# A change to a kernel

A Trainium2 kernel in Tile. Each change is traced through the code before it is run; then its result is given, and at the end why.

## The reference

~~~python
import numpy as np
import jax
import jax.numpy as jnp
def _softmax(x, axis=-1):
    return jax.nn.softmax(x, axis=axis)
def _gelu(x):
    return jax.nn.gelu(x, approximate=True)
def _silu(x):
    return jax.nn.silu(x)
def _sigmoid(x):
    return jax.nn.sigmoid(x)
def _layernorm(x, axis=-1, eps=1e-5):
    m = jnp.mean(x, axis=axis, keepdims=True)
    v = jnp.var(x, axis=axis, keepdims=True)
    return (x - m) / jnp.sqrt(v + eps)
def _scatter_add(tgt, idx, src, axis=0):
    return tgt.at[idx].add(src)
def _segment_sum(src, seg, n):
    return jax.ops.segment_sum(src, seg, n)
kernel_name = 'mk_rec_standalone_d1_rec_9f20fc'
def setup_inputs(seed: int = 0):
    np.random.seed(seed)
    _w = jnp.asarray
    def _rec_inputs():
        import jax
        import jax.numpy as jnp
        _rk = jax.random.key(seed)
        r_sparse_embedding = -9.29491e-06 + 0.100016 * jax.random.normal(jax.random.fold_in(_rk, 1), (1024, 39, 64), jnp.float32)
        return r_sparse_embedding
    r_sparse_embedding = _rec_inputs()
    def _L0_rec_setup():
        import jax, jax.numpy as jnp
        import numpy as np
        B, F, E = (2048, 39, 64)
        HID = [64, 64, 64]
        def _cin_layer(Xk, X0, W, b):
            O = W.shape[0]
            Hk, Fdim = (Xk.shape[1], X0.shape[1])
            Wr = W.reshape(O, Hk, Fdim)
            return jnp.einsum('bhe,bfe,ohf->boe', Xk, X0, Wr) + b[None, :, None]
        key = jax.random.key(seed)
        ks = jax.random.split(key, 10)
        x = jax.random.normal(ks[0], (B, F, E), dtype=jnp.float32) * 0.1
        in0, in12 = (F * F, F * HID[0])
        W0 = jax.random.normal(ks[1], (HID[0], in0), dtype=jnp.float32) * 0.02
        b0 = jnp.zeros((HID[0],), dtype=jnp.float32)
        W1 = jax.random.normal(ks[2], (HID[1], in12), dtype=jnp.float32) * 0.02
        b1 = jnp.zeros((HID[1],), dtype=jnp.float32)
        W2 = jax.random.normal(ks[3], (HID[2], in12), dtype=jnp.float32) * 0.02
        b2 = jnp.zeros((HID[2],), dtype=jnp.float32)
        fc_w = jax.random.normal(ks[4], (1, sum(HID)), dtype=jnp.float32) * 0.05
        fc_b = jnp.zeros((1,), dtype=jnp.float32)
        return {'sparse_embedding': x, 'W0': W0, 'b0': b0, 'W1': W1, 'b1': b1, 'W2': W2, 'b2': b2, 'fc_w': fc_w, 'fc_b': fc_b}
    _L0_rec_all = _L0_rec_setup()
    _L0_rec_in = {k: v for k, v in _L0_rec_all.items() if k in ('W0', 'b0', 'W1', 'b1', 'W2', 'b2', 'fc_w', 'fc_b', )}
    del _L0_rec_all
    return {
        "r_sparse_embedding": r_sparse_embedding,
        "L0_rec_W0": _L0_rec_in["W0"],
        "L0_rec_b0": _L0_rec_in["b0"],
        "L0_rec_W1": _L0_rec_in["W1"],
        "L0_rec_b1": _L0_rec_in["b1"],
        "L0_rec_W2": _L0_rec_in["W2"],
        "L0_rec_b2": _L0_rec_in["b2"],
        "L0_rec_fc_w": _L0_rec_in["fc_w"],
        "L0_rec_fc_b": _L0_rec_in["fc_b"],
    }
def reference(r_sparse_embedding, L0_rec_W0, L0_rec_b0, L0_rec_W1, L0_rec_b1, L0_rec_W2, L0_rec_b2, L0_rec_fc_w, L0_rec_fc_b):
    import jax
    import jax.numpy as jnp
    def _L0_rec_ref(sparse_embedding, W0, b0, W1, b1, W2, b2, fc_w, fc_b):
        import jax, jax.numpy as jnp
        import numpy as np
        B, F, E = (2048, 39, 64)
        HID = [64, 64, 64]
        def _cin_layer(Xk, X0, W, b):
            O = W.shape[0]
            Hk, Fdim = (Xk.shape[1], X0.shape[1])
            Wr = W.reshape(O, Hk, Fdim)
            return jnp.einsum('bhe,bfe,ohf->boe', Xk, X0, Wr) + b[None, :, None]
        X0 = sparse_embedding
        Xk = X0
        outs = []
        for W, b in ((W0, b0), (W1, b1), (W2, b2)):
            Xk = _cin_layer(Xk, X0, W, b)
            outs.append(Xk.sum(axis=-1))
        cin_output = jnp.concatenate(outs, axis=-1)
        return cin_output @ fc_w.T + fc_b
    y = _L0_rec_ref(r_sparse_embedding, L0_rec_W0, L0_rec_b0, L0_rec_W1, L0_rec_b1, L0_rec_W2, L0_rec_b2, L0_rec_fc_w, L0_rec_fc_b)
    return y
~~~

## The kernel

This version passes the check below. Parts that the changes do not touch are left out, as marked.

~~~python
from contextlib import ExitStack
import concourse.bass as bass
import concourse.tile as tile
from concourse import mybir
from concourse._compat import with_exitstack
F32 = mybir.dt.float32
I32 = mybir.dt.int32
AF = mybir.ActivationFunctionType
ALU = mybir.AluOpType
AX = mybir.AxisListType
B, F, E, H = 1024, 39, 64, 64
FH = F * H
FT = F + 1
NG = 3
K = NG * F
NX = 128 - K
NT = 5
STEP = (0, 2, 2, 3, 1)
BASE = (0, 35, 11, 1, 17)
OFFSET = (0, 1, 3, 2, -1)
ONLY = 9
PAIRS = ((0, 1), (0, 2), (3, 1), (3, 2), (0, 4), (3, 4))
NPAIR = len(PAIRS)
SQUARE = 32
NCHUNK = NPAIR + 2
MM = 512
SUB = 1024
BLK = 2048
NA = 10
NQ = NA // 2
NW = 3
NF = F // NW
BB = BLK // E
SB = SUB // E
NBLK = B // BB
NTAB = 3
NY = 3
TILES = 4
ROWS = 128 // TILES
NPART = NBLK // 2
WHOLE = (0, 1, NPART - 1)
SHIFT = (0, 1, 2, 3, 7, 11, 15, 19)
NK, NG5 = 4, 5
REST = F - ROWS
LEFT = len(SHIFT)
RIGHT = LEFT + 1
NSLOT = RIGHT + NG5
ODD = NK * NG5 + NK
LINEAR = ODD + 1
NTURN = (LINEAR + TILES) // TILES
YB = B // 4
U_STEPS = ((10, -29), (20, -8), (23, -2), (25, -36), (28, 32))
V_STEPS = ((0, -3), (20, 6), (25, 33), (28, -35), (31, -39))
def label(i, row):
    if row < K:
        return (row % F + BASE[i] + STEP[i] * (row // F)) % F
    e = row - K
    if i == NT - 1 and e < ONLY:
        return F
    return 3 * e + (e >= ONLY) + (e > ONLY) + OFFSET[i]
def small_labels(r):
    u = 4 + r + 2 * min(r, 23) + sum(by for at, by in U_STEPS if r >= at)
    return u, u + sum(by for at, by in V_STEPS if r >= at)
# ... lines 64 to 70 left out
    runs = []
# ... lines 72 to 90 left out
RUNS = [
    split([(label(i, row), label(k, row)) for row in range(128)], _taken) for i, k in PAIRS
]
RUNS.append(split([small_labels(r) for r in range(SQUARE)], _taken))
RUNS.append(split([(small_labels(r)[0], F) for r in range(SQUARE)], _taken))
# ... lines 96 to 98 left out
def cin_kernel(ctx: ExitStack, tc: tile.TileContext, x, w0t, b0, w1, b1, w2, b2, fc_w, fc_b, out):
    nc = tc.nc
    PSUM = bass.MemoryType.PSUM
    DRAM = bass.MemoryType.DRAM
    const = ctx.enter_context(tc.tile_pool(name="const", bufs=1))
    dram = ctx.enter_context(tc.tile_pool(name="dram", bufs=1, space=DRAM))
    prods = ctx.enter_context(tc.tile_pool(name="prods", bufs=4))
    psum = ctx.enter_context(tc.tile_pool(name="psum", bufs=8, space=PSUM))
    ctx.enter_context(tc.manual_schedule())
    xv = x.rearrange("b f e -> f b e")
    xd = [dram.tile([2 * FT, BLK], F32, name=f"xd{k}") for k in range(NTAB)]
    xh = [dram.tile([F, SUB], F32, name=f"xh{k}") for k in range(2)]
    def bank(name):
        return psum.tile([128, MM], F32, name=name, tag="po")
    def load(n, engine=nc.sync):
        first = n % 2 * FT
        engine.dma_start(
            xd[n // 2 % NTAB][first : first + F].rearrange("f (b e) -> f b e", e=E),
            xv[:, n * BB : (n + 1) * BB, :],
        )
    def gather_rows(dst, table, k):
        nc.gpsimd.indirect_dma_start(
            dst, None, table, bass.IndirectOffsetOnAxis(ap=lists[:, k : k + 1], axis=0)
        )
    def tiles_of(n):
        return rt[(n + (n // 2 == NPART - 1)) % 2]
    def roll(n, tiles=range(NT)):
        for i in tiles:
            k = n % 2 * NT + i
            gather_rows(tiles_of(n)[:, i], xd[n // 2 % NTAB][: FT if k < NT else 2 * FT], k)
    def roll_small(n):
        table = xd[n // 2 % NTAB].rearrange("f (t c) -> (f t) c", c=SUB)
        for k, dst in enumerate((ut, vt)):
            gather_rows(dst[n // 2 % 2], table, 2 * NT + k)
    wa = const.tile([128, NCHUNK, 3 * H], F32, name="wa")
    columns = const.tile([128, 3], F32, name="columns")
    v2 = const.tile([128, 128], F32, name="v2")
    v2v = v2.rearrange("p (low s b) -> p low s b", s=2, b=32)
    twice = const.tile([128, H, 2], F32, name="twice")
    b2s = const.tile([H, 1], F32, name="b2s")
    b1s = const.tile([128, 1], F32, name="b1s")
    b0s = const.tile([128, 1], F32, name="b0s")
    fc0s = columns[:, 1:2]
    fcb = const.tile([NY * 32, 1], F32, name="fcb")
    wfin = const.tile([H + F, 1], F32, name="wfin")
    kfin = const.tile([NY * 32, 1], F32, name="kfin")
    lists = const.tile([128, 2 * NT + 2], I32, name="lists")
    seat = const.tile([128, 1], F32, name="seat")
    place = const.tile([128, 1], I32, name="place")
    narrow = const.tile([128, NSLOT], I32, name="narrow")
    rt = [const.tile([128, NT, BLK], F32, name=f"r{k}") for k in range(2)]
    ut = [const.tile([128, SUB], F32, name=f"u{k}") for k in range(2)]
    vt = [const.tile([128, SUB], F32, name=f"v{k}") for k in range(2)]
    ones = const.tile([16, 2, 128], F32, name="ones")
    ones1 = const.tile([16, 2, 128], F32, name="ones1")
    both = const.tile([128, F * FT], F32, name="both")
    pairs = const.tile([128, NCHUNK, 128], F32, name="pairs")
    unit = const.tile([128, 128], F32, name="unit")
    def product(n, c, cols=slice(0, BLK), p=None):
        if p is None:
            p = prods.tile([128, BLK], F32, name="p", tag="p")
        if c < NPAIR:
            i, k = PAIRS[c]
            r = tiles_of(n)
            nc.vector.tensor_tensor(p[:, cols], r[:, i, cols], r[:, k, cols], ALU.mult)
        else:
            nc.vector.tensor_tensor(p[:, 0:SUB], ut[n // 2 % 2], vt[n // 2 % 2], ALU.mult)
        return p
    prep = tc.tile_pool(name="prep", bufs=1)
    with prep as prep:
        w2s = prep.tile([128, FH // 2], F32, name="w2s")
        w1s = prep.tile([128, FH // 2], F32, name="w1s")
        w0s = prep.tile([NW * F, NF * H], F32, name="w0s")
        flat = prep.tile([128, 4, NA, 32], F32, name="flat")
        fcrow = prep.tile([1, 3 * H], F32, name="fcrow")
        fcrow2 = prep.tile([1, 2, H, 2], F32, name="fcrow2")
        fc2 = prep.tile([128, H], F32, name="fc2")
        warm = prep.tile([1, 1], F32, name="warm")
        apart = prep.tile([128, 128], I32, name="apart")
        shifts = prep.tile([128, 3, NT], F32, name="shifts")
        steps_at = prep.tile([128, 2, 5], F32, name="steps_at")
        steps_by = prep.tile([128, 2, 5], F32, name="steps_by")
        lane = prep.tile([128, 1], I32, name="lane")
        parity = prep.tile([128, 2], I32, name="parity")
        mask = prep.tile([128, 2], F32, name="mask")
        nc.vector.memset(ones, 1.0)
        nc.vector.memset(fc2, 0.0)
        nc.vector.memset(v2, 0.0)
        nc.vector.memset(warm, 0.0)
        nc.vector.memset(wfin[0:H], 1.0)
        nc.sync.dma_start(fcrow, fc_w)
        def load_half(k):
            nc.scalar.dma_start(
                xh[k].rearrange("f (b e) -> b f e", e=E), x[k * SB : (k + 1) * SB]
            )
# ... lines 194 to 197 left out
        load_half(1)
        nc.gpsimd.iota(place, pattern=[[0, 1]], base=0, channel_multiplier=1)
        nc.gpsimd.iota(apart, pattern=[[1, 128]], base=0, channel_multiplier=-1)
        nc.scalar.copy(warm, warm)
        nc.scalar.copy(
            pairs.rearrange("p c n -> p (c n)"),
            nc.const_aps.tensor(0.0, (128, NCHUNK * 128), F32),
        )
        pv = [bank("pv") for _ in range(2)]
# ... lines 207 to 209 left out
        small = bank("small")
        def spin(n=1, cols=MM // 2):
            for _ in range(n):
                nc.tensor.matmul(
                    idle[:, 0:cols],
                    nc.const_aps.tensor(1.0, (128, 128), F32),
                    nc.const_aps.tensor(1.0, (128, cols), F32),
                    start=True,
                    stop=True,
                )
        spin()
        tmp = prep.tile([128, 16], F32, name="tmp")
        wide = prep.tile([128, 5, NT], F32, name="wide")
        fields_of = prep.tile([128, NT], F32, name="fields_of")
        used = [0]
        def new():
            used[0] += 1
            return tmp[:, used[0] - 1 : used[0]]
        def step(x, at, by, out=None):
            out = new() if out is None else out
            nc.vector.tensor_scalar(out, x, at, by, ALU.is_ge, ALU.mult)
            return out
        def fused(out, x, scalar, y, op0, op1):
            nc.vector.scalar_tensor_tensor(out, x, scalar, y, op0, op1)
        row, j, f0, late, v, extra = (new() for _ in range(6))
        nc.vector.tensor_scalar(parity[:, 1:2], place, 1, None, ALU.bitwise_and)
        nc.gpsimd.tensor_copy(mask[:, 1:2], parity[:, 1:2])
        nc.gpsimd.tensor_scalar(mask[:, 0:1], mask[:, 1:2], -1.0, 1.0, ALU.mult, ALU.add)
        for i in range(NT):
            at = OFFSET[i] - 3 * K + (0 if i < NT - 1 else -F)
            for k, by in enumerate((STEP[i], BASE[i], at)):
                nc.gpsimd.memset(shifts[:, k, i : i + 1], float(by))
        one = ones[0:1, 0, 0:1]
        def double(dst, src):
            for s in range(2):
                nc.gpsimd.tensor_copy(dst[:, :, s], src)
        def turn(dst, row):
            nc.tensor.matmul(dst, row, one, start=True, stop=True)
        def turn_row(h, at, row, k):
            turn(small[h : h + H, at : at + 1], row[:, k * H : k * H + H])
        def turn_twice(at, row, k):
            turn(small[:, at : at + 1], row[:, k].rearrange("p h s -> p (h s)"))
        double(fcrow2[:, 1], fcrow[:, 2 * H : 3 * H])
        double(fcrow2[:, 0], fcrow[:, H : 2 * H])
        for k, series in enumerate((U_STEPS, V_STEPS)):
            for i, (at, by) in enumerate(series):
                nc.gpsimd.memset(steps_at[:, k, i : i + 1], float(at))
                nc.gpsimd.memset(steps_by[:, k, i : i + 1], float(by))
        bothv = both.rearrange("p (a b) -> p a b", b=FT)
        nc.gpsimd.memset(bothv[0:H, :, F], 0.0)
        for h in (0, H):
            turn_row(h, 1, fcrow, 0)
        for at, k in ((0, 1), (6, 0)):
            turn_twice(at, fcrow2, k)
        turn_row(0, 2, fcrow, 2)
        spin(1, MM // 4)
        nc.vector.tensor_copy(row, place)
        step(row, F, 1.0, j)
        step(row, K + ONLY, 1.0, late)
        fused(j, row, 2.0 * F, j, ALU.is_ge, ALU.add)
        fused(v, row, float(K + ONLY + 1), late, ALU.is_ge, ALU.add)
        step(row, K, 1.0, extra)
        fused(f0, j, -float(F), row, ALU.mult, ALU.add)
        fused(v, row, 3.0, v, ALU.mult, ALU.add)
        nc.vector.tensor_scalar(wide[:, 0], shifts[:, 1], f0, None, ALU.add)
        nc.vector.tensor_scalar(wide[:, 3], shifts[:, 2], v, None, ALU.add)
        fused(wide[:, 1], shifts[:, 0], j, wide[:, 0], ALU.mult, ALU.add)
        nc.vector.tensor_scalar(
            wide[:, 3, NT - 1 : NT], wide[:, 3, NT - 1 : NT], late, float(F), ALU.mult, ALU.add
        )
        nc.vector.tensor_scalar(fc2[:, 0::32], mask, small[:, 0:1], None, ALU.mult)
        step(wide[:, 1], F, -float(F), wide[:, 2])
        nc.vector.tensor_tensor(wide[:, 1], wide[:, 1], wide[:, 2], ALU.add)
        nc.vector.tensor_tensor(wide[:, 4], wide[:, 3], wide[:, 1], ALU.subtract)
        fused(fields_of, wide[:, 4], extra, wide[:, 1], ALU.mult, ALU.add)
        nc.vector.tensor_copy(lists[:, 0:NT], fields_of)
        nc.vector.tensor_scalar(lists[:, NT : 2 * NT], fields_of, float(FT), None, ALU.add)
        def fill_ones(k, engine, src):
            engine.dma_start(xd[k][F::FT].rearrange("r (p c) -> p r c", c=128), src)
        fill_ones(0, nc.gpsimd, ones)
        nc.vector.tensor_scalar(unit, apart, 0, None, ALU.is_equal)
        for h in (0, H):
            rows = slice(h, h + H)
# ... lines 293 to 296 left out
        both_of = prep.tile([128, 2], F32, name="both_of")
        jumps = prep.tile([128, 2], F32, name="jumps")
# ... lines 299 to 312 left out
        blocks = prep.tile([128, 2, 320], F32, name="blocks")
# ... lines 314 to 325 left out
        def turn_w0(k):
            n = min(128, NF * H - k * 128)
            nc.tensor.transpose(
                pw[k // 4][0:n, k % 4 * NW * F : (k % 4 + 1) * NW * F],
                w0s[:, k * 128 : k * 128 + n],
                unit[0 : NW * F, 0 : NW * F],
            )
# ... lines 333 to 343 left out
        def spread_v2(u, lo, n):
            rows = slice(H * u, H * u + H)
            nc.tensor.matmul(
                pv[u][:, 0:n],
                twice[rows].rearrange("p h s -> p (h s)"),
                column[rows, lo : lo + n],
                start=True,
                stop=True,
            )
# ... lines 353 to 356 left out
        for u, at, low, lo, n in ((0, 0, 1, 0, 20), (1, 0, 1, 20, 12), (1, 12, 0, 0, 7)):
# ... lines 358 to 402 left out
        for k, a in groups:
            new = NA * k - a
            rows = slice(NA * k, a + NA)
            copy = nc.scalar.copy if k < 3 else nc.vector.tensor_copy
            copy(bothv[H:128, rows, 0:32], flat[H:128, k, new:])
            if k > 1:
                first = slice(0, 3) if k == 2 else slice(k, k + 1)
                nc.scalar.copy(
                    bothv[H:128, NA * first.start : rows.stop, 32:FT].rearrange(
                        "h (k a) b -> h k a b", k=first.stop - first.start
# ... lines 413 to 415 left out
        first = [prods.tile([128, BLK], F32, name="p", tag="p") for _ in range(3)]
    def weight_rows(c):
        for at, n, a, b, sa, sb in RUNS[c]:
            out = pairs[:, c, at : at + n]
            def diagonal(p, q, sp, sq):
                at, by = p * FT + q, sp * FT + sq
                return both[:, at : at + by * (n - 1) + 1 : by]
            if b == F or a == b:
                nc.scalar.copy(out, diagonal(a, b, sa, sb))
            else:
                nc.vector.tensor_tensor(
                    out, diagonal(a, b, sa, sb), diagonal(b, a, sb, sa), ALU.add
                )
    def spread(c):
        for n in (SQUARE, 2 * SQUARE):
            nc.scalar.copy(pairs[:, c, n : 2 * n], pairs[:, c, 0:n])
    turned = []
    def weight_turn(c):
        place = len(turned) % 4 * 128
        if not place:
            tr = bank("tr")
        else:
            tr = turned[-1]
        turned.append(tr)
        nc.tensor.transpose(tr[:, place : place + 128], pairs[:, c], unit)
        nc.scalar.copy(wa[:, c, 0 : 2 * H], tr[:, place : place + 2 * H])
        nc.scalar.copy(wa[:, c, 2 * H :], tr[:, place : place + H])
    work = ctx.enter_context(tc.tile_pool(name="work", bufs=2))
    late = ctx.enter_context(tc.tile_pool(name="late", bufs=1))
    wc = late.tile([128, NTURN, 2 * H], F32, name="wc")
    wn = late.tile([128, TILES, NTURN, 2 * H], F32, name="wn")
    shift_of = late.tile([128, NSLOT], F32, name="shift_of")
    slot_of = late.tile([128, NSLOT], F32, name="slot_of")
    wrap_of = late.tile([128, NSLOT], F32, name="wrap_of")
    lane_of = late.tile([128, 1], I32, name="lane_of")
    scratch = late.tile([128, 4], F32, name="scratch")
    sums = const.tile([H + F, B], F32, name="sums")
    po, g = {}, {}
    def open_block(n):
        if n not in po:
            po[n] = [bank("po") for _ in range(BLK // MM)]
    def multiply(n, c, p, quarters=range(BLK // MM)):
        open_block(n)
        for m in quarters:
            side = m % 2 * H
            nc.tensor.matmul(
                po[n][m],
                wa[:, c, side : side + 2 * H],
                p[:, bass.ts(m, MM)],
                start=n % 2 == 0 and c == 0,
                stop=n % 2 == 1 and c == NPAIR - 1,
            )
    def join(n, p):
        open_block(n + 1)
        def tiles(t, side):
            rows = slice(SQUARE * t, SQUARE * t + SQUARE)
            return rows, po[n + t // 2][2 * t % 4 + side]
        for side in range(2):
            for t in range(4):
                for half in range(2):
                    rows, dst = tiles(t, side)
                    at = (side + half) * H
                    nc.tensor.matmul(
                        dst[half * H : half * H + H],
                        wa[rows, NPAIR, at : at + H],
                        p[rows, bass.ts(side, MM)],
                        start=t >= 2,
                        stop=t < 2 and half == side,
                    )
        for t in range(4):
            for side in range(2):
                rows, dst = tiles(t, side)
                half = (1 - side) * H
                nc.tensor.matmul(
                    dst[half : half + H],
                    wa[rows, NPAIR + 1, H : 2 * H],
                    ut[n // 2 % 2][rows, bass.ts(side, MM)],
                    start=False,
                    stop=t < 2,
                )
    flat_pairs = pairs.rearrange("p c n -> p (c n)")
    def slot_shifts():
        at = (*SHIFT, ROWS, *(ROWS + by for by in SHIFT[NK - 1 :]))
        for k, by in enumerate(at):
            nc.gpsimd.memset(shift_of[:, k : k + 1], float(by))
    def slot_lists():
        i, k, last, back = (scratch[:, m : m + 1] for m in range(4))
        def fused(out, x, scalar, y, op0, op1):
            nc.vector.scalar_tensor_tensor(out, x, scalar, y, op0, op1)
        nc.vector.tensor_scalar(lane_of, place, ROWS - 1, None, ALU.bitwise_and)
        nc.vector.tensor_copy(i, lane_of)
        nc.vector.tensor_scalar(k, i, float(REST), None, ALU.is_ge)
        for m in (2, 3):
            fused(k, i, float(m * REST), k, ALU.is_ge, ALU.add)
        nc.vector.tensor_scalar(last, i, float(4 * REST), None, ALU.is_ge)
        nc.vector.tensor_tensor(k, k, last, ALU.add)
        nc.vector.tensor_scalar(slot_of, shift_of, i, None, ALU.add)
        nc.vector.tensor_scalar(back, k, -float(REST), None, ALU.mult)
        fused(back, last, -float(F - REST + 3), back, ALU.mult, ALU.add)
        left, right = slot_of[:, LEFT:RIGHT], slot_of[:, RIGHT:]
        fused(left, k, 1.0 - REST, left, ALU.mult, ALU.add)
        nc.vector.tensor_scalar(right, right, back, None, ALU.add)
        nc.vector.tensor_scalar(wrap_of, slot_of, float(F), -float(F), ALU.is_ge, ALU.mult)
        nc.vector.tensor_tensor(slot_of, slot_of, wrap_of, ALU.add)
        fused(left, last, float(F), left, ALU.mult, ALU.max)
        nc.vector.tensor_scalar(narrow, slot_of, 2.0, seat, ALU.mult, ALU.add)
    def cells(a, b, *steps):
        one = both[:, a * FT + b : a * FT + b + 1]
        return bass.AP(one.tensor, one.offset, [list(one.ap[0]), *(list(s) for s in steps)])
    def part_rows():
        def add(out, a, b, *steps):
            return lambda: nc.vector.tensor_tensor(
                out,
                cells(a, b, *((da * FT + db, n) for da, db, n in steps)),
                cells(b, a, *((db * FT + da, n) for da, db, n in steps)),
                ALU.add,
            )
        def copy(out, a, b, *steps):
            return lambda: nc.scalar.copy(
                out, cells(a, b, *((da * FT + db, n) for da, db, n in steps))
            )
        found = []
        for j in range(NG5):
            out = flat_pairs[:, NK * j * ROWS : NK * (j + 1) * ROWS].rearrange(
                "p (k i) -> p k i", i=ROWS
            )
            b = SHIFT[NK - 1 + j]
            n = NK if j else NK - 1
            wrap = min(ROWS, F - b)
            found.append(add(out[:, 0:n, 0:wrap], 0, b, (1, 0, n), (1, 1, wrap)))
            if wrap < ROWS:
                found.append(add(out[:, 0:n, wrap:], wrap, 0, (1, 0, n), (1, 1, ROWS - wrap)))
            if not j:
                found.append(copy(out[:, n], b, b, (1, 1, ROWS)))
        out = flat_pairs[:, NK * NG5 * ROWS : LINEAR * ROWS].rearrange("p (j i) -> p j i", i=ROWS)
        for k in range(NK):
            at = REST * k
            runs = [(0, REST - k), (REST - k, REST)] if k else [(0, REST)]
            for lo, hi in runs:
                a = (ROWS + k + lo) % F
                found.append(
                    add(out[:, 1:, at + lo : at + hi], a, lo, (0, NK, NG5 - 1), (1, 1, hi - lo))
                )
        edge = F - ROWS - SHIFT[NK - 1]
        rest = out[:, 0, 0 : NK * REST].rearrange("p (k t) -> p k t", t=REST)
        n = NK - 1
        found.append(add(rest[:, 0:n, 0:edge], ROWS, F - edge, (1, 0, n), (1, 1, edge)))
        for k in range(n):
            ends = sorted({edge, max(edge, REST - k), REST})
            for lo, hi in zip(ends, ends[1:]):
                found.append(
                    add(rest[:, k, lo:hi], (ROWS + k + lo) % F, lo - edge, (1, 1, hi - lo))
                )
        found.append(copy(rest[:, n, 0:edge], F - edge, F - edge, (1, 1, edge)))
        found.append(copy(rest[:, n, edge:], 0, 0, (1, 1, REST - edge)))
        found.append(copy(out[:, :, NK * REST :], 0, F, (NK, 0, NG5), (1, 0, ROWS - NK * REST)))
        n = NG5 * (ROWS - NK * REST)
        at = LINEAR * ROWS + n - SHIFT[NK]
        found.append(copy(flat_pairs[:, at : at + F - n], n, F, (1, 0, F - n)))
        zeros = flat_pairs[:, LINEAR * ROWS : at]
        found.append(
            lambda: nc.scalar.copy(
                zeros, nc.const_aps.tensor(0.0, (128, zeros.shape[1]), F32)
            )
        )
        return found
# ... lines 582 to 599 left out
    def slot(k, j):
        alone = {6: ut[0], 7: vt[0], LEFT: ut[1], RIGHT + NK: vt[1]}
        if j in alone:
            return alone[j]
        at = j if j < 6 else 6 + j - RIGHT
        return rt[k % 2].rearrange("p i c -> p (i c)")[:, bass.ts(at, SUB)]
    def slots(k, first, n, side):
        at = 0 if first == 0 else 6
        wide = rt[k % 2].rearrange("p i c -> p (i c)")[:, at * SUB : (at + n) * SUB]
        return wide.rearrange("p (k c) -> p k c", c=SUB)[:, :, bass.ts(side, MM)]
    def gather_slots(k, *which):
        table = xd[k % NTAB].rearrange("f (t c) -> (f t) c", c=SUB)
        for j in which:
            nc.gpsimd.indirect_dma_start(
                slot(k, j),
                None,
                table,
                bass.IndirectOffsetOnAxis(ap=narrow[:, j : j + 1], axis=0),
            )
    def part_product(k, group, side):
        p = prods.tile([128, BLK], F32, name="p", tag="p")
        if group == "odd":
            nc.vector.tensor_tensor(p[:, 0:SUB], slot(k, LEFT), slot(k, RIGHT + NK), ALU.mult)
            return p, [(ODD, 0), (ODD, 1)]
        one = NK - 1 + group if group < NG5 else LEFT
        many = 0 if group < NG5 else RIGHT
        nc.vector.tensor_tensor(
            p.rearrange("p (k c) -> p k c", k=NK),
            slots(k, many, NK, side),
            slot(k, one)[:, bass.ts(side, MM)].unsqueeze(1).to_broadcast([128, NK, MM]),
            ALU.mult,
        )
        return p, [(NK * group + j, side) for j in range(NK)]
    opened = set()
    def open_part(k, side):
        if 2 * k + side not in po:
            po[2 * k + side] = [bank("po") for _ in range(TILES)]
    def weights(c, s):
        q, u = c // TILES, c % TILES
        rows = slice(ROWS * s, ROWS * s + ROWS)
        return wc[rows, q] if s == u else wn[rows, u, q]
    def part_multiply(k, units, p, last):
        for u, (c, side) in enumerate(units):
            open_part(k, side)
# ... lines 644 to 656 left out
    def part_linear(k):
        for s in range(TILES):
            rows = slice(ROWS * s, ROWS * s + ROWS)
            for side in range(2):
                half = (1 - (s + side) % 2) * H
                nc.tensor.matmul(
                    po[2 * k + side][s][half : half + H],
                    weights(LINEAR, s)[:, H : 2 * H],
                    slot(k, NK)[rows, bass.ts(side, MM)],
                    start=False,
                    stop=False,
                )
    def part_fields(k):
        for side in range(2):
            for b in range(2):
                if side:
                    gt = work.tile([H + F, SUB], F32, name="g", tag="g")
                else:
                    gt = spare[b]
                g[k, side, b] = gt
                rows = xd[k % NTAB][b * FT : b * FT + F]
                nc.sync.dma_start(
                    gt[H : H + F].rearrange("p (h c) -> p h c", h=2),
                    rows.rearrange("f (h s c) -> f h s c", s=2, c=MM)[:, :, side],
                )
    def part_finish(k, side):
        z = [work.tile([128, MM], F32, name="z", tag="z") for _ in range(2)]
        then = [
            finish_bank(2 * k + side, s, (s + side) % 2, z[s // 2], g[k, side, s // 2], s % 2)
            for s in range(TILES)
        ]
        for do in then:
            do()
    def part_sum(k, side, b):
        at = 2 * k * BB + b * BB
        nc.vector.tensor_reduce(
            sums[:, at : at + BB].rearrange("p (h s b) -> p h s b", h=2, s=2)[:, :, side],
            g[k, side, b].rearrange("p (h b e) -> p h b e", h=2, e=E),
            AX.X,
            ALU.add,
        )
    def fields(n):
        g[n] = []
        for m in range(BLK // SUB):
            gt = work.tile([H + F, SUB], F32, name="g", tag="g")
            nc.scalar.copy(gt[H : H + F], tiles_of(n)[0:F, 0, bass.ts(m, SUB)])
            g[n].append(gt)
    def finish_bank(n, m, odd, z, gt, place):
        one, other = slice(odd * H, odd * H + H), slice(H - odd * H, 2 * H - odd * H)
        nc.scalar.activation(z[one], po[n][m][other], AF.Identity, bias=fc0s[other])
        at = bass.ts(place, MM)
        return lambda: nc.vector.scalar_tensor_tensor(
            gt[0:H, at], po[n][m][one], b0s[one], z[one], ALU.add, ALU.mult
        )
    def finish(n, sum_too=True):
        z = [work.tile([128, MM], F32, name="z", tag="z") for _ in range(BLK // SUB)]
        then = [
            finish_bank(n, m, m % 2, z[m // 2], g[n][m // 2], m % 2) for m in range(BLK // MM)
        ]
        for m in range(BLK // MM):
            then[m]()
            if m % 2 and sum_too:
                sum_up(n, m // 2)
    def sum_up(n, m):
        b_at = n * BB + m * SB
        nc.vector.tensor_reduce(
            sums[:, b_at : b_at + SB],
            g[n][m].rearrange("p (b e) -> p b e", e=E),
            AX.X,
            ALU.add,
        )
    def finish_quarter(n, m):
        z = work.tile([128, MM], F32, name="z", tag="z")
        finish_bank(n, m, m % 2, z, g[n][m // 2], m % 2)()
        b_at = n * BB + m * MM // E
        nc.vector.tensor_reduce(
            sums[:, b_at : b_at + MM // E],
            g[n][m // 2][:, bass.ts(m % 2, MM)].rearrange("p (b e) -> p b e", e=E),
            AX.X,
            ALU.add,
        )
    def last_weights(pk):
        for low, at, n in ((1, 0, 32), (0, 32, F - 32)):
            nc.tensor.matmul(
                pk[at : at + n, 0:1], v2v[:, low, 0, 0:n], b1s, start=True, stop=True
            )
        fc1 = v2v[:, 0, 0, F - 32 : FT - 32]
        total = pk[0 : NY * 32, 1:2]
        nc.tensor.matmul(total, b1s.to_broadcast([128, NY * 32]), fc1, start=True, stop=False)
        nc.tensor.matmul(
            total, b2s.to_broadcast([H, NY * 32]), columns[0:H, 2:3], start=False, stop=True
        )
        nc.scalar.copy(wfin[H : H + F], pk[0:F, 0:1])
        nc.scalar.activation(kfin, total, AF.Identity, bias=fcb, scale=float(E))
    AHEAD = 4
    TAIL = 2
    def whole_steps(k):
        n = 2 * k
        return [(n, c) for c in range(NPAIR + 1)] + [(n + 1, c) for c in range(NPAIR)]
    PART = (
        *((0, 0), (1, 0), (0, 1), (1, 1), (2, 0), (2, 1), (3, 0), (3, 1), ("odd", 0)),
# ... lines 758 to 760 left out
    for k in range(NPART):
        steps += whole_steps(k) if k in WHOLE else [(k, *t) for t in PART]
    over = {at: s[0] for at, s in enumerate(steps) if len(s) == 2 and s[1] == NPAIR - s[0] % 2}
    where = {s: at for at, s in enumerate(steps)}
    spare = [flat_pairs[0 : H + F], both[0 : H + F, 0:SUB]]
    AREA = (*range(6), *range(RIGHT, RIGHT + NK))
    first_part = WHOLE[-2] + 1
    last_part = WHOLE[-1] - 1
    p = {}
    for k, (n, c) in enumerate(steps[:3]):
        p[n, c] = first[k]
        if k != 1:
            weight_rows(c)
        if not k:
            weight_turn(c)
            spin()
        if k < 2:
            for m in range(2):
                product(n, c, slice(m * MM, (m + 1) * MM), p[n, c])
                if not k and not m:
                    weight_rows(steps[1][1])
        else:
            product(n, c, halves[0], p[n, c])
    nc.scalar.copy(columns[0:H, 1:3], small[0:H, 1:3])
    nc.scalar.copy(fc0s[H:128], small[H:128, 1:2])
    for n, c in steps[:3]:
        product(n, c, halves[1], p[n, c])
    n, c = steps[3]
    weight_rows(c)
    p[n, c] = product(n, c, halves[0])
    product(n, c, halves[1], p[n, c])
    for k, (n, c) in enumerate(steps[:3]):
        multiply(n, c, p[n, c], (0,))
        if k < 2:
            weight_turn(steps[k + 1][1])
        multiply(n, c, p[n, c], (1,))
    units_of = {}
    sums_due = []
    rows_due = []
    def whole_step(at, n, c):
        if (n, c) in ((0, NPAIR - 1), (2, 0)):
            load(2 * n + 4 - n // 2 * 2)
            load(2 * n + 5 - n // 2 * 2)
        quarters = range(BLK // MM)
        if at < 3:
            quarters = quarters[2:]
        if at < NPAIR and at > 1:
            multiply(n, c, p[n, c], quarters[:1])
            weight_turn(steps[at + 1][1])
            quarters = quarters[1:]
            if at == NPAIR - 1:
                multiply(n, c, p[n, c], quarters[:2])
                weight_turn(NPAIR + 1)
                quarters = quarters[2:]
        if (n, c) == (2, NPAIR - 1):
            multiply(n, c, p[n, c], quarters[:2])
            quarters = quarters[2:]
            part_turns(first_part)
        if c == NPAIR:
            join(n, p.pop((n, c)))
            if n == 2:
                gather_slots(first_part, LEFT, RIGHT + NK, 7, *range(RIGHT, RIGHT + NK))
        else:
            multiply(n, c, p.pop((n, c)), quarters)
        if not at:
            fields(0)
            nc.scalar.copy(ones1, ones)
            fill_ones(1, nc.sync, ones1)
            for k in (2, 3):
                load(k)
        if at == NPAIR - 2:
            weight_rows(NPAIR + 1)
            for k in (NPAIR, NPAIR + 1):
                spread(k)
        if (n, c) == (1, NPAIR - 1):
            slot_shifts()
            rows_due.extend(part_rows())
    def part_step(k, group, side):
        step = k, group, side
        tail = group == NG5
        part_multiply(k, units_of.pop(step), p.pop(step), tail)
        if (group, side) == (0, 1):
            part_linear(k)
        if tail:
            part_finish(k, side)
            sums_due.extend((k, side, b) for b in range(2))
    def make(at):
        step = steps[at]
        if len(step) == 2:
            n, c = step
            if at <= NPAIR:
                weight_rows(c)
            p[n, c] = product(n, c)
            if c == NPAIR - 1 and n < 2:
                roll(n + 2)
                if not n:
                    roll_small(2)
            if (n, c) == (2, NPAIR - 1):
                gather_slots(first_part, *range(7))
            return
        p[step], units_of[step] = part_product(*step)
        k, at = step[0], PART.index(step[1:])
        if at < len(AREA) and k < last_part:
            gather_slots(k + 1, AREA[at])
        elif at < NT and k == last_part:
            roll(2 * NPART - 2, (at,))
        if k < last_part:
            gather_slots(k + 1, *{7: (6,), 8: (RIGHT + NK,), 11: (7,), 12: (LEFT,)}.get(at, ()))
        elif at == len(PART) - 1:
            roll(2 * NPART - 1)
            roll_small(2 * NPART - 2)
    for at, step in enumerate(steps[:-TAIL]):
        if len(step) == 2:
            whole_step(at, *step)
        else:
            part_step(*step)
        joint = at in over and len(steps[at + 1]) == 3
        if joint:
            finish(over[at], False)
            sums_due.extend((over[at], m) for m in range(2))
        if at - 1 in over and len(step) == 2:
            finish(over[at - 1])
            fields(over[at - 1] + 1)
        if at + AHEAD < len(steps):
            make(at + AHEAD)
        if sums_due and not joint and not (len(step) == 3 and step[1] in (4, NG5)):
            due = sums_due.pop(0)
            if len(due) == 2:
                sum_up(*due)
            else:
                part_sum(*due)
            if not sums_due and len(step) == 2:
                fields(step[0])
        if step == (2, 0):
            slot_lists()
        for do in rows_due[:6]:
            do()
        del rows_due[:6]
        if len(step) == 3 and step[1:] == (2, 1):
            part_fields(step[0])
        k = step[0] if len(step) == 3 else step[0] // 2
        if step == (3, 1) or len(step) == 3 and step[1:] == (2, 1) and k + 3 < NPART:
            load(2 * k + 6)
            load(2 * k + 7)
    for m in range(BLK // MM):
        for n, c in steps[-TAIL:]:
            multiply(n, c, p[n, c], (m,))
        finish_quarter(NBLK - 1, m)
    last_weights(bank("pk"))
    y = const.tile([NY * 32, YB], F32, name="y")
    yl = const.tile([1, YB], F32, name="yl")
    outv = out.rearrange("(t b) o -> t (b o)", b=YB)
    done = YB - MM // E
    py = bank("py")
    for t in range(NY):
        nc.tensor.matmul(
            py[32 * t : 32 * t + 32, 0:YB],
            wfin.to_broadcast([H + F, 32]),
# ... lines 919 to 922 left out
    nc.scalar.activation(y, py[0 : NY * 32, 0:YB], AF.Identity, bias=kfin)
    nc.sync.dma_start(outv[0:NY], y[0 : NY * 32 : 32])
    for lo, hi in ((0, done), (done, YB)):
        py = bank("py")[0:1, 0 : hi - lo]
        nc.tensor.matmul(
            py, wfin, sums[:, NY * YB + lo : NY * YB + hi], start=True, stop=True
        )
        if hi < YB:
            nc.scalar.activation(yl[:, lo:hi], py, AF.Identity, bias=kfin[0:1])
        else:
            nc.vector.tensor_scalar(yl[:, lo:hi], py, kfin[0:1], None, ALU.add)
    nc.scalar.dma_start(outv[NY : NY + 1], yl)
def kernel(
# ... lines 936 to 944 left out
):
    import numpy as np
    import concourse.bacc as bacc
    from concourse.bass_utils import run_bass_kernel_spmd
# ... lines 949 to 960 left out
    arrays, args = {}, []
    for name, a in ins.items():
        a = np.ascontiguousarray(a)
        arrays[f"in_{name}"] = a
        args.append(
            nc.dram_tensor(f"in_{name}", a.shape, mybir.dt.from_np(a.dtype), kind="ExternalInput").ap()
        )
    args.append(nc.dram_tensor("out_y", (B, 1), F32, kind="ExternalOutput").ap())
# ... lines 969 to 973 left out
~~~

## The check

Each version is built for the chip and then run in the instruction-level simulator with its race detector on. The run must end, and the outputs must be finite and agree with the reference within bounds. A version can fail by a data race, a semaphore race, a deadlock, NaN or inf, wrong values, a read of memory that it has not written, or a refusal by the build. The simulator fills memory that was never written with NaN and refuses most reads of bytes that still belong to an earlier tile. Tile gives a tile its slot at its first write; tiles of one tag take their slots in the order in which the code first writes them, while other ready work may be reordered; a deadlock over slots is found when the kernel is built.

## Change 1, to the kernel above

~~~diff
--- before.py
+++ after.py
@@ -1,4 +1,5 @@
 from contextlib import ExitStack
+from itertools import zip_longest
 import concourse.bass as bass
 import concourse.tile as tile
 from concourse import mybir
@@ -146,6 +147,7 @@
     seat = const.tile([128, 1], F32, name="seat")
     place = const.tile([128, 1], I32, name="place")
     narrow = const.tile([128, NSLOT], I32, name="narrow")
+    shift_of = const.tile([128, NSLOT], F32, name="shift_of")
     rt = [const.tile([128, NT, BLK], F32, name=f"r{k}") for k in range(2)]
     ut = [const.tile([128, SUB], F32, name=f"u{k}") for k in range(2)]
     vt = [const.tile([128, SUB], F32, name=f"v{k}") for k in range(2)]
@@ -239,6 +241,8 @@
             at = OFFSET[i] - 3 * K + (0 if i < NT - 1 else -F)
             for k, by in enumerate((STEP[i], BASE[i], at)):
                 nc.gpsimd.memset(shifts[:, k, i : i + 1], float(by))
+        for k, by in enumerate((*SHIFT, ROWS, *(ROWS + by for by in SHIFT[NK - 1 :]))):
+            nc.gpsimd.memset(shift_of[:, k : k + 1], float(by))
         one = ones[0:1, 0, 0:1]
         def double(dst, src):
             for s in range(2):
@@ -444,7 +448,6 @@
     late = ctx.enter_context(tc.tile_pool(name="late", bufs=1))
     wc = late.tile([128, NTURN, 2 * H], F32, name="wc")
     wn = late.tile([128, TILES, NTURN, 2 * H], F32, name="wn")
-    shift_of = late.tile([128, NSLOT], F32, name="shift_of")
     slot_of = late.tile([128, NSLOT], F32, name="slot_of")
     wrap_of = late.tile([128, NSLOT], F32, name="wrap_of")
     lane_of = late.tile([128, 1], I32, name="lane_of")
@@ -494,31 +497,31 @@
                     stop=t < 2,
                 )
     flat_pairs = pairs.rearrange("p c n -> p (c n)")
-    def slot_shifts():
-        at = (*SHIFT, ROWS, *(ROWS + by for by in SHIFT[NK - 1 :]))
-        for k, by in enumerate(at):
-            nc.gpsimd.memset(shift_of[:, k : k + 1], float(by))
     def slot_lists():
         i, k, last, back = (scratch[:, m : m + 1] for m in range(4))
-        def fused(out, x, scalar, y, op0, op1):
-            nc.vector.scalar_tensor_tensor(out, x, scalar, y, op0, op1)
-        nc.vector.tensor_scalar(lane_of, place, ROWS - 1, None, ALU.bitwise_and)
-        nc.vector.tensor_copy(i, lane_of)
-        nc.vector.tensor_scalar(k, i, float(REST), None, ALU.is_ge)
+        found = []
+        def due(do, *args):
+            found.append(lambda: do(*args))
+        scalar, tensor = nc.vector.tensor_scalar, nc.vector.tensor_tensor
+        fused = nc.vector.scalar_tensor_tensor
+        due(scalar, lane_of, place, ROWS - 1, None, ALU.bitwise_and)
+        due(nc.vector.tensor_copy, i, lane_of)
+        due(scalar, k, i, float(REST), None, ALU.is_ge)
         for m in (2, 3):
-            fused(k, i, float(m * REST), k, ALU.is_ge, ALU.add)
-        nc.vector.tensor_scalar(last, i, float(4 * REST), None, ALU.is_ge)
-        nc.vector.tensor_tensor(k, k, last, ALU.add)
-        nc.vector.tensor_scalar(slot_of, shift_of, i, None, ALU.add)
-        nc.vector.tensor_scalar(back, k, -float(REST), None, ALU.mult)
-        fused(back, last, -float(F - REST + 3), back, ALU.mult, ALU.add)
+            due(fused, k, i, float(m * REST), k, ALU.is_ge, ALU.add)
+        due(scalar, last, i, float(4 * REST), None, ALU.is_ge)
+        due(tensor, k, k, last, ALU.add)
+        due(scalar, slot_of, shift_of, i, None, ALU.add)
+        due(scalar, back, k, -float(REST), None, ALU.mult)
+        due(fused, back, last, -float(F - REST + 3), back, ALU.mult, ALU.add)
         left, right = slot_of[:, LEFT:RIGHT], slot_of[:, RIGHT:]
-        fused(left, k, 1.0 - REST, left, ALU.mult, ALU.add)
-        nc.vector.tensor_scalar(right, right, back, None, ALU.add)
-        nc.vector.tensor_scalar(wrap_of, slot_of, float(F), -float(F), ALU.is_ge, ALU.mult)
-        nc.vector.tensor_tensor(slot_of, slot_of, wrap_of, ALU.add)
-        fused(left, last, float(F), left, ALU.mult, ALU.max)
-        nc.vector.tensor_scalar(narrow, slot_of, 2.0, seat, ALU.mult, ALU.add)
+        due(fused, left, k, 1.0 - REST, left, ALU.mult, ALU.add)
+        due(scalar, right, right, back, None, ALU.add)
+        due(scalar, wrap_of, slot_of, float(F), -float(F), ALU.is_ge, ALU.mult)
+        due(tensor, slot_of, slot_of, wrap_of, ALU.add)
+        due(fused, left, last, float(F), left, ALU.mult, ALU.max)
+        due(scalar, narrow, slot_of, 2.0, seat, ALU.mult, ALU.add)
+        return found
     def cells(a, b, *steps):
         one = both[:, a * FT + b : a * FT + b + 1]
         return bass.AP(one.tensor, one.offset, [list(one.ap[0]), *(list(s) for s in steps)])
@@ -713,10 +716,12 @@
         then = [
             finish_bank(n, m, m % 2, z[m // 2], g[n][m // 2], m % 2) for m in range(BLK // MM)
         ]
-        for m in range(BLK // MM):
-            then[m]()
-            if m % 2 and sum_too:
-                sum_up(n, m // 2)
+        def piece(k):
+            for m in (2 * k, 2 * k + 1):
+                then[m]()
+            if sum_too:
+                sum_up(n, k)
+        return piece
     def sum_up(n, m):
         b_at = n * BB + m * SB
         nc.vector.tensor_reduce(
@@ -797,7 +802,14 @@
     units_of = {}
     sums_due = []
     rows_due = []
+    ends = []
+    rolls_due = []
     def whole_step(at, n, c):
+        if at == NPAIR - 1:
+            nc.scalar.copy(ones1, ones)
+            fill_ones(1, nc.sync, ones1)
+            for k in (2, 3):
+                load(k)
         if (n, c) in ((0, NPAIR - 1), (2, 0)):
             load(2 * n + 4 - n // 2 * 2)
             load(2 * n + 5 - n // 2 * 2)
@@ -824,17 +836,13 @@
             multiply(n, c, p.pop((n, c)), quarters)
         if not at:
             fields(0)
-            nc.scalar.copy(ones1, ones)
-            fill_ones(1, nc.sync, ones1)
-            for k in (2, 3):
-                load(k)
         if at == NPAIR - 2:
             weight_rows(NPAIR + 1)
             for k in (NPAIR, NPAIR + 1):
                 spread(k)
-        if (n, c) == (1, NPAIR - 1):
-            slot_shifts()
-            rows_due.extend(part_rows())
+        if at == NK:
+            for pair in zip_longest(slot_lists(), part_rows()):
+                rows_due.extend(do for do in pair if do)
     def part_step(k, group, side):
         step = k, group, side
         tail = group == NG5
@@ -852,11 +860,11 @@
                 weight_rows(c)
             p[n, c] = product(n, c)
             if c == NPAIR - 1 and n < 2:
-                roll(n + 2)
+                rolls_due.append(lambda: roll(n + 2))
                 if not n:
-                    roll_small(2)
+                    rolls_due.append(lambda: roll_small(2))
             if (n, c) == (2, NPAIR - 1):
-                gather_slots(first_part, *range(7))
+                rolls_due.append(lambda: gather_slots(first_part, *range(7)))
             return
         p[step], units_of[step] = part_product(*step)
         k, at = step[0], PART.index(step[1:])
@@ -876,13 +884,27 @@
             part_step(*step)
         joint = at in over and len(steps[at + 1]) == 3
         if joint:
-            finish(over[at], False)
+            for m, piece in enumerate([finish(over[at], False)] * 2):
+                piece(m)
             sums_due.extend((over[at], m) for m in range(2))
         if at - 1 in over and len(step) == 2:
-            finish(over[at - 1])
-            fields(over[at - 1] + 1)
+            n = over[at - 1]
+            piece = finish(n)
+            ends.extend((lambda: piece(0), lambda: (piece(1), fields(n + 1))))
+            if n > 1:
+                for do in ends:
+                    do()
+                ends.clear()
+        for do in rows_due[:12]:
+            do()
+        del rows_due[:12]
         if at + AHEAD < len(steps):
             make(at + AHEAD)
+        for do in ends[:1]:
+            do()
+        del ends[:1]
+        while at > NK and not ends and rolls_due:
+            rolls_due.pop(0)()
         if sums_due and not joint and not (len(step) == 3 and step[1] in (4, NG5)):
             due = sums_due.pop(0)
             if len(due) == 2:
@@ -891,11 +913,6 @@
                 part_sum(*due)
             if not sums_due and len(step) == 2:
                 fields(step[0])
-        if step == (2, 0):
-            slot_lists()
-        for do in rows_due[:6]:
-            do()
-        del rows_due[:6]
         if len(step) == 3 and step[1:] == (2, 1):
             part_fields(step[0])
         k = step[0] if len(step) == 3 else step[0] // 2
~~~

### Trace

1. Hunks in order.
 - An import of `zip_longest`.
 - `shift_of` moves from pool `late` to pool `const`: [128, 14] F32, 56 bytes per partition.
 - Its 14 GpSimd memsets move into the prep section, and `slot_shifts` goes.
 - `slot_lists` returns deferred vector calls.
 - `finish` returns `piece(k)`.
 - New lists `ends` and `rolls_due` appear.
 - `ones1`, `fill_ones(1)` and `load(2)`, `load(3)` move from step 0 to step 5.
 - `part_rows` and `slot_lists` start at step 4 (`at == NK`), twelve calls per trip and before `make`.
 - `roll`, `roll_small` and the first `gather_slots` are deferred.
 - The second half of a block's end, with `fields`, moves one trip later for blocks 0 and 1.

2. Numbers. BB is 32, NBLK 32, NPART 16, WHOLE (0, 1, 15). Steps 0–6 are n=0, 7–12 n=1, 13–19 n=2, 20–25 n=3, and part steps follow. `over` holds 6:0, 12:1, 19:2, 25:3 and the end of n=30 and n=31. `make(at + 4)` runs ahead.

3. `shift_of`: who writes it before its read? The new loop covers 8 shifts, ROWS and 5 sums, which is 14 = NSLOT columns, with the same tuple as the removed helper. The reader is `due(scalar, slot_of, shift_of, i, ...)`, run at step 5. A GpSimd memset into SBUF is legal. A const tile is not handed back with `prep`, so nothing reuses its bytes. Growth is 56 bytes less the same in `late`; a full space total cannot be formed, because some prep lines are left out.

4. Deferred `slot_lists`: do the lambdas bind late? `due(do, *args)` makes a fresh scope per call, and `float(m * REST)` is evaluated at the call. The 16 calls keep their order, so `k`, `last`, `back`, `left`, `right` and `narrow` are computed as before. `zip_longest` alternates them with part rows without reordering either list; `if do` drops only the None padding.

5. `part_rows` overwrites `pairs`, which `weight_turn` still transposes. Is a chunk overwritten before its turn? The list has 9 calls for groups 0–4 (2, 1, 2, 2, 2), 7 for the odd rows, 6 adds for the rest and 5 copies: 27.
 Trip 4 runs 6 slot calls and part calls 0–5, which write chunks 0, 0, 1, 2, 2, 3. By then `weight_turn(steps[at + 1][1])` has turned chunk 5 in `whole_step(4)`, and chunks 0–4 earlier.
 Trip 5 runs part calls 6–11. Call 9 writes flat columns from 672 up to 800, reaching chunk 6 (768–896).
 `whole_step(5)` comes first and turns chunk 6 at `quarters[:1]`, then `weight_turn(NPAIR + 1)` for chunk 7. The last writer of the old contents is `spread` in step 4, also earlier. `make`'s `weight_rows(6)` ran at trip 2. No old chunk is lost.

6. End of the row list: trip 6 does slot calls 12–15 with 8 part calls, and trip 7 the last 7. `part_turns(first_part)` runs at step 18 and the first gather with `narrow` at trip 14, both later. The body of `part_turns` is left out, but its call site has not moved. `add` and `copy` bind their arguments as parameters; `zeros` is assigned once.

7. Tables: does a roll read `xd[1]` before its load? Trip 5 runs `whole_step(5)`, which issues the copy to `ones1`, `fill_ones(1, ...)`, `load(2)` and `load(3)`, then `load(4)` and `load(5)` into `xd[2]`. `rolls_due` is drained later in that trip, since `at > NK` first holds there and `ends` is empty. So `roll(2)` follows its writers in code, and Tile supplies the waits on the DMA completions. The Trainium skill's DMA page says that queue order alone would not order them; here the tracked dependency does. `roll_small(2)` writes `ut[1]` and `vt[1]`, first needed by product (2,6), made at trip 15.

8. `rolls_due` closures: `lambda: roll(n + 2)` takes `n` from that call of `make`, and this path returns without reassigning it. The values are 2, then 3. Product (2,0) is made at trip 9, after `roll(2)` at trip 5. Product (3,0) is made at trip 16, after `roll(3)`.

9. Could `roll(3)` overwrite `rt[1]` before `fields(1)` copies it? At trip 7 `ends` gets two entries and runs `piece(0)`. At trip 8 `make(12)` emits product (1,5) and queues `roll(3)`; then `for do in ends[:1]` runs `piece(1), fields(1)`; then `while ... not ends` issues the roll. The read comes first.
 The same at trip 14: `make(18)` queues `gather_slots(first_part, *range(7))`, `fields(2)` reads `rt[0]`, then the gather overwrites it. Slot 6 is `ut[0]`, last read by `join(0)` at step 6.

10. `ends` lambdas do bind late, to the outer `n` and `piece`. Does anything rebind either before the second entry runs? `n` in that loop changes only under `at - 1 in over`, at trips 7, 13, 20 and in the last block. The joint loop's `piece` is set at trip 25. The pending entries run at trips 8 and 14, and trip 20 clears at once because `n > 1`. Both names still hold the right block.

11. Slots. `finish(0)` makes two `z` tiles of two buffers; the next `z` is at trip 13, after `piece(1)` at 8. `fields(1)` takes the two `g` slots after both `sum_up(0, ...)`. In PSUM, `po[0]` and `po[1]` use 8 banks; `po[2]` opens at step 13, after the last read of `po[0]` at trip 8. `po[1]` is released at trip 14, before `part_turns` and `po[3]` at 18. No first write precedes, in code, the release it needs.

12. The joint branch evaluates `[finish(over[at], False)] * 2` once, then calls pieces 0 and 1, so four banks finish without sums, as before. The last block takes the immediate path.

13. Forecast: no fault found. The riskiest new access is `roll(3)` over `rt[1]` against the delayed `fields(1)`, closed by `while at > NK and not ends and rolls_due`. Next is the early overwrite of `pairs`, closed by the turns of chunks 6 and 7 inside `whole_step(5)`. A pass is expected; the remaining doubt lies in the lines left out.

Verdict before the run: it passes the check (chance of passing: 92 in 100).

### Result

The version passed the check. It also gave the right result on a Trainium2 chip.

## Why change 1 passed

A near version produced NaN or inf:

~~~text
NonfiniteError: xd1_69 has 262144 nan elements, 100% of the runs that the gather moves
~~~

From that version to this one:

~~~diff
--- before.py
+++ after.py
@@ -904,5 +904,5 @@
             do()
         del ends[:1]
-        while not ends and rolls_due:
+        while at > NK and not ends and rolls_due:
             rolls_due.pop(0)()
         if sums_due and not joint and not (len(step) == 3 and step[1] in (4, NG5)):
~~~

Change 1 moves `fill_ones(1, nc.sync, ones1)` and `load(2)`, `load(3)` from step 0 to `if at == NPAIR - 1:`, step 5. The gathers that read that table are queued earlier: `make(at + AHEAD)` reaches (0, 5) at trip 1 and appends `roll(2)` and `roll_small(2)`. The drain `while at > NK and not ends and rolls_due` first holds at trip 5, after `whole_step(5)` has issued the fill and both loads, so `roll(2)` follows its writers in code and Tile can order it behind them.

The near version lacks `at > NK`. `ends` is empty at trip 1, so its `roll(2)` is issued there, four trips before any write to `xd[1]`. The message names that table: `xd1_69`, 262144 NaN elements. That is 128 × 2048, one whole gathered tile `tiles_of(n)[:, i]`, and "100% of the runs that the gather moves" fits a table not written at all. Dependency tracking cannot make a read wait for a write that comes later in code. The rule comes from the code and the message together with the check's statement that unwritten memory holds NaN.

The trace in hindsight. The forecast was right. Step 7 decided it: it asked whether a roll reads `xd[1]` before its load and closed that with the trip at which `at > NK` first holds. One detail in step 5 is off: call 9 (`out[:, 1:, 0:7]` of the odd rows) writes from column 672 only up to 774, not 800. It still reaches chunk 6 at 768, so the step's conclusion stands. The counts recompute: 14 shift columns, 16 slot calls, 27 part-row calls, `make(12)` at trip 8, `make(18)` at trip 14. Step 13 ranked `roll(3)` over `rt[1]` as riskiest; the near run instead exposed `roll(2)` on `xd[1]`, and the `while` line quoted in step 13 guards both. Steps 3, 6 and 11 touch left-out lines (the space total, `part_turns`); the passing build and run settle those doubts for the checker, and the chip gave the right result.

To carry over. When table loads are moved later and their gathers are put in a deferred queue, find the first loop trip at which the queue can drain and check that the loads and fills are issued before it in code.
